# A change to a kernel

A Trainium2 kernel in Tile. Each change is traced through the code before it is run; then its result is given, and at the end why.

## The inputs

From the reference program:

~~~python
kernel_name = 'mk_adaln_d1_jaxref_r4_a8c630'
_drawn_inputs = setup_inputs
def setup_inputs(seed: int=0):
    np.random.seed(seed)
    _w = jnp.asarray
    def _L0_attn_setup():
        import jax, jax.numpy as jnp
        import numpy as np
        B, S, DIM = (2, 512, 256)
        H, DH = (16, 64)
        WIN = 128
        key = jax.random.key(seed)
        k1, k2, k3 = jax.random.split(key, 3)
        x = jax.random.normal(k1, (B, S, DIM), dtype=jnp.float32)
        Wqkv = jax.random.normal(k2, (DIM, 3 * H * DH), dtype=jnp.float32) * DIM ** (-0.5)
        Wout = jax.random.normal(k3, (H * DH, DIM), dtype=jnp.float32) * (H * DH) ** (-0.5)
        return {'x': x, 'Wqkv': Wqkv, 'Wout': Wout}
    _L0_attn_in = _L0_attn_setup()
    def _L0_ffn_setup():
        import math
        import jax, jax.numpy as jnp
        import numpy as np
        B, L, D, FF, E, K = (4, 512, 256, 1024, 8, 2)
        CAPACITY_FACTOR = 1.25
        T = B * L
        CAP = math.ceil(CAPACITY_FACTOR * T * K / E)
        key = jax.random.key(seed)
        ks = jax.random.split(key, 7)
        return {'h': jax.random.normal(ks[0], (B, L, D), dtype=jnp.float32), 'gate_w': 0.02 * jax.random.normal(ks[1], (E, D), dtype=jnp.float32), 'gate_b': jnp.zeros((E,), dtype=jnp.float32), 'W1': 0.02 * jax.random.normal(ks[2], (E, D, FF), dtype=jnp.float32), 'b1': jnp.zeros((E, FF), dtype=jnp.float32), 'W2': 0.02 * jax.random.normal(ks[3], (E, FF, D), dtype=jnp.float32), 'b2': jnp.zeros((E, D), dtype=jnp.float32)}
    _L0_ffn_in = _L0_ffn_setup()
    _L0_c = _w((lambda *s: np.random.randn(*s).astype(np.float32) * 0.05)(2, 256))
    _L0_wmod = _w((lambda *s: np.random.randn(*s).astype(np.float32) * 0.05)(256, 6 * 256) * 256 ** (-0.5))
    _d = {'L0_attn_x': _L0_attn_in['x'], 'L0_attn_Wqkv': _L0_attn_in['Wqkv'], 'L0_attn_Wout': _L0_attn_in['Wout'], 'L0_ffn_gate_w': _L0_ffn_in['gate_w'], 'L0_ffn_gate_b': _L0_ffn_in['gate_b'], 'L0_ffn_W1': _L0_ffn_in['W1'], 'L0_ffn_b1': _L0_ffn_in['b1'], 'L0_ffn_W2': _L0_ffn_in['W2'], 'L0_ffn_b2': _L0_ffn_in['b2'], 'L0_c': _L0_c, 'L0_wmod': _L0_wmod}
    _x0 = _d['L0_attn_x']
    _d['L0_attn_x'] = jax.random.normal(jax.random.fold_in(jax.random.key(seed), 1), (2, 2048, 256), dtype=_x0.dtype)
    del _x0
    return _d
def setup_inputs(seed=0):
    import zlib
    import numpy as np
    out = dict(_drawn_inputs(seed))
    spreads = {'L0_ffn_gate_b': (0.0, 0.8), 'L0_ffn_b1': (0.0, 0.8), 'L0_ffn_b2': (0.0, 0.8)}
    factors = {'L0_ffn_gate_w': 5.811, 'L0_ffn_W1': 7.522, 'L0_ffn_W2': 6.024}
    for name, (base, spread) in spreads.items():
        noise = np.random.default_rng([zlib.crc32(name.encode()), seed]).standard_normal(out[name].shape)
        drawn = base * np.exp(spread * noise) if base else spread * noise
        out[name] = jnp.asarray(drawn.astype(out[name].dtype))
    for name, factor in factors.items():
        out[name] = (out[name] * factor).astype(out[name].dtype)
    return out
~~~

## The kernel

This version passes the check below. Parts that the changes do not touch are left out, as marked.

~~~python
from contextlib import ExitStack
import concourse.bass as bass
import concourse.tile as tile
from concourse import mybir
from concourse._compat import with_exitstack
from concourse.masks import make_identity
FP = mybir.dt.float32
FR = mybir.dt.float32r
I32 = mybir.dt.int32
AF = mybir.ActivationFunctionType
ALU = mybir.AluOpType
AX = mybir.AxisListType
PSUM = bass.MemoryType.PSUM
DRAM = bass.MemoryType.DRAM
P = 128
EPS = 1e-5
MASKED = -1e30
LOG_TINY = -87.33654
BIG = 3.0e38
@with_exitstack
def adaln_block_kernel(
    ctx: ExitStack,
# ... lines 23 to 35 left out
):
    nc = tc.nc
    B, S, D = x.shape
    DH = 64
    H = wqkv.shape[1] // 3 // DH
    HD = H * DH
    E, _, FF = w1.shape
    CAP = 640
    KC = 2
    NSLOT = E * CAP
    T = B * S
    NT = T // P
    ND = D // P
    NP = H // 2
    NF = FF // P
    NB = CAP // P
    SBT = 2
    NG = NT // SBT
    GPB = S // P // SBT
    TS = SBT * P
    LOW = NB - SBT
    LATE = E * SBT * P
    QSCALE = DH ** -0.5
    ROW = D + 8
    TOK = D
    WGT = D + 2
    xf = x.rearrange("b s d -> (b s) d")
    of = out.rearrange("b s d -> (b s) d")
    dram = ctx.enter_context(tc.tile_pool(name="dram", bufs=1, space=DRAM))
    xbuf = [dram.tile([NSLOT, ROW], FP, name=f"xbuf{k}", tag=f"xbuf{k}") for k in range(KC)]
    const = ctx.enter_context(tc.tile_pool(name="const", bufs=1))
    bigw = ctx.enter_context(tc.tile_pool(name="bigw", bufs=1))
    stage = ctx.enter_context(tc.tile_pool(name="stage", bufs=2))
    ps = ctx.enter_context(tc.tile_pool(name="ps", bufs=2, space=PSUM))
    def bank(name):
        return ps.tile([P, 512], FP, tag="bank", name=name)
    ident = const.tile([P, P], FP, name="ident")
    rows = const.tile([P, B, 4, D], FP, name="rows")
    rowd = dram.tile([B, 4, D], FP, name="rowd", tag="rowd")
    b1T = const.tile([P, E * NF], FP, name="b1T")
    tri = const.tile([P, P], FP, name="tri")
    ones = const.tile([P, P], FP, name="ones")
    gwT = const.tile([P, ND, E], FP, name="gwT")
    gbias = const.tile([P, E], FP, name="gbias")
    rev = const.tile([P, E], FP, name="rev")
    pref = const.tile([P, NT + 1, KC, E], FP, name="pref")
    tokid = const.tile([P, NT], I32, name="tokid")
    eps = const.tile([P, SBT], FP, name="eps")
    mhalf = const.tile([P, SBT], FP, name="mhalf")
    xp = ctx.enter_context(tc.tile_pool(name="xp", bufs=4))
    cl = ctx.enter_context(tc.tile_pool(name="close", bufs=2))
    small = ctx.enter_context(tc.tile_pool(name="small", bufs=3))
    def split(hi, lo, raw, scale=None):
        if scale is None:
            nc.scalar.copy(hi, raw)
            nc.vector.tensor_tensor(lo, raw, hi, ALU.subtract)
        else:
            nc.scalar.mul(hi, raw, scale)
            nc.vector.scalar_tensor_tensor(lo, raw, scale, hi, ALU.mult, ALU.subtract)
    def load_split(hi, lo, src, shape, name, scale=None):
        raw = stage.tile(shape, FP, tag="raw", name=f"raw_{name}")
        nc.sync.dma_start(out=raw, in_=src)
        split(hi, lo, raw, scale)
    def load_expert(e, pool, tag):
        w = pool.tile([P, 2, ND * FF + NF * D], FR, tag=tag, name=f"we_{e}", bufs=1)
        wa = w[:, :, 0 : ND * FF].rearrange("p a (k f) -> p a k f", k=ND)
        wb = w[:, :, ND * FF :].rearrange("p a (k d) -> p a k d", k=NF)
        for i in range(2):
            s = slice(i * FF // 2, (i + 1) * FF // 2)
            load_split(
                wa[:, 0, :, s], wa[:, 1, :, s], w1[e, :, s].rearrange("(k p) f -> p k f", p=P),
                [P, ND, FF // 2], f"w1_{e}_{i}",
            )
        for i in range(2):
            s = slice(i * NF // 2, (i + 1) * NF // 2)
            load_split(
                wb[:, 0, s, :], wb[:, 1, s, :],
                w2[e, i * FF // 2 : (i + 1) * FF // 2, :].rearrange("(k p) d -> p k d", p=P),
                [P, NF // 2, D], f"w2_{e}_{i}",
            )
        return wa, wb
    attn = ExitStack()
    aw = attn.enter_context(tc.tile_pool(name="attn_w", bufs=1))
    wq = bigw.tile([P, 2, ND, 3 * HD], FR, tag="big", name="wq")
    wo = aw.tile([P, 2, NP, D], FR, name="wo")
    mask = aw.tile([P, 2, 2 * P], FP, name="mask")
    kr = aw.tile([P, 2, NP, 2 * SBT, P], FR, name="kr")
    cols = aw.tile([P, 2, ND, B], FP, name="cols")
    def load_x(g):
        xg = xp.tile([P, SBT, D], FP, tag="x", name=f"x_{g}")
        nc.sync.dma_start(
            out=xg, in_=xf[g * TS : (g + 1) * TS, :].rearrange("(t p) d -> p t d", p=P)
        )
        return xg
    xs = {}
    with tc.tile_pool(name="setup", bufs=1) as sp:
        cr = sp.tile([B * ND, P], FP, name="cr")
        nc.sync.dma_start(out=cr, in_=c.rearrange("b (k p) -> (b k) p", p=P))
        xs[0] = load_x(0)
        wm = sp.tile([P, ND, 6 * D], FP, name="wm")
        wmv = wmod.rearrange("(k p) f -> p k f", p=P)
        nc.sync.dma_start(out=wm[:, :, 0 : 2 * D], in_=wmv[:, :, 0 : 2 * D])
        gw = sp.tile([E, D], FP, name="gw")
        nc.scalar.dma_start(out=gw, in_=gate_w)
        b1r = sp.tile([E * NF, P], FP, name="b1r")
        nc.scalar.dma_start(out=b1r, in_=b1.rearrange("e (k p) -> (e k) p", p=P))
        nc.scalar.dma_start(
            out=gbias, in_=gate_b.rearrange("(a e) -> a e", a=1).to_broadcast([P, E])
        )
        make_identity(nc, ident)
        sg = sp.tile([B * ND, P], FP, name="sg")
        nc.scalar.activation(sg, cr, AF.Exp, scale=-1.0)
        nc.vector.tensor_scalar(sg, sg, 1.0, None, ALU.add)
        nc.vector.reciprocal(sg, sg)
        nc.vector.tensor_tensor(sg, sg, cr, ALU.mult)
        tp = bank("tp_c")
        nc.tensor.transpose(tp[:, 0 : B * ND], sg, ident[0 : B * ND, 0 : B * ND])
        scT = sp.tile([P, B, ND], FP, name="scT")
        nc.vector.tensor_copy(scT.rearrange("p b k -> p (b k)"), tp[:, 0 : B * ND])
        mc = bank("mod_cols")
        for m in range(2):
            for d in range(ND):
                o = (m * ND + d) * B
                for k in range(ND):
                    nc.tensor.matmul(
                        out=mc[:, o : o + B],
                        lhsT=wm[:, k, m * D + d * P : m * D + (d + 1) * P],
                        rhs=scT[:, :, k],
                        start=(k == 0),
                        stop=(k == ND - 1),
                    )
        colf = cols.rearrange("p m d b -> p (m d b)")
        nc.vector.tensor_copy(colf[:, 0 : ND * B], mc[:, 0 : ND * B])
        nc.vector.tensor_scalar(
            colf[:, ND * B : 2 * ND * B], mc[:, ND * B : 2 * ND * B], 1.0, None, ALU.add
        )
        for i in range(2):
            for j in range(3):
                f = slice(j * HD + i * HD // 2, j * HD + (i + 1) * HD // 2)
                load_split(
                    wq[:, 0, :, f], wq[:, 1, :, f], wqkv[:, f].rearrange("(k p) f -> p k f", p=P),
                    [P, ND, HD // 2], f"wq{i}_{j}", QSCALE if j == 0 else None,
                )
            if i == 0:
                nc.sync.dma_start(out=wm[:, :, 2 * D :], in_=wmv[:, :, 2 * D :])
        for i in range(2):
            s = slice(i * NP // 2, (i + 1) * NP // 2)
            load_split(
                wo[:, 0, s, :], wo[:, 1, s, :],
                wout[i * HD // 2 : (i + 1) * HD // 2, :].rearrange("(k p) d -> p k d", p=P),
                [P, NP // 2, D], f"wo{i}",
            )
        nc.gpsimd.memset(ones, 1.0)
        nc.gpsimd.affine_select(
            out=tri, in_=ones, pattern=[[1, P]], compare_op=ALU.is_gt, fill=0.0,
            base=0, channel_multiplier=-1,
        )
        zero = sp.tile([P, P], FP, name="zero")
        nc.gpsimd.memset(zero, 0.0)
        for i in range(2):
            nc.gpsimd.affine_select(
                out=mask[:, i, i * P : (i + 1) * P], in_=zero, pattern=[[1, P]],
                compare_op=ALU.is_gt, fill=MASKED, base=0, channel_multiplier=-1,
            )
            nc.gpsimd.affine_select(
                out=mask[:, i, (1 - i) * P : (2 - i) * P], in_=zero, pattern=[[-1, P]],
                compare_op=ALU.is_ge, fill=MASKED, base=0, channel_multiplier=1,
            )
        irev = sp.tile([P, E], I32, name="irev")
        nc.gpsimd.iota(irev, pattern=[[-P, E]], base=E * P, channel_multiplier=0)
        nc.vector.tensor_copy(rev, irev)
        nc.gpsimd.iota(tokid, pattern=[[P, NT]], base=0, channel_multiplier=1)
        nc.vector.memset(pref[:, 0, :, :], 0.0)
        nc.vector.memset(eps, EPS)
        nc.vector.memset(mhalf, -0.5)
        tp = bank("tp_g")
        for k in range(ND):
            nc.tensor.transpose(
                tp[:, k * E : (k + 1) * E], gw[:, k * P : (k + 1) * P], ident[0:E, 0:E]
            )
        nc.vector.tensor_copy(gwT.rearrange("p k e -> p (k e)"), tp[:, 0 : ND * E])
        tp = bank("tp_b1")
        nc.tensor.transpose(tp[:, 0 : E * NF], b1r, ident[0 : E * NF, 0 : E * NF])
        nc.vector.tensor_copy(b1T, tp[:, 0 : E * NF])
        wide4 = sp.tile([B, 4, D], FP, name="wide4")
        sgn = sp.tile([B, D], FP, name="sgn")
        mag = sp.tile([B, D], FP, name="mag")
        for g in range(2):
            mr = bank(f"mod_rows{g}")
            for k in range(ND):
                nc.tensor.matmul(
                    out=mr[0:B, :],
                    lhsT=scT[:, :, k],
                    rhs=wm[:, k, (2 + 2 * g) * D : (4 + 2 * g) * D],
                    start=(k == 0),
                    stop=(k == ND - 1),
                )
            gate, plain = (mr[0:B, 0:D], mr[0:B, D:]) if g == 0 else (mr[0:B, D:], mr[0:B, 0:D])
            nc.vector.tensor_scalar(sgn, gate, 0.0, 2.0, ALU.is_ge, ALU.mult)
            nc.vector.tensor_scalar(sgn, sgn, -1.0, None, ALU.add)
            nc.vector.tensor_tensor(mag, gate, sgn, ALU.mult)
            nc.vector.scalar_tensor_tensor(
                wide4[:, 3 * g, :], mag, 0.25, sgn, ALU.max, ALU.mult
            )
            if g == 0:
                nc.vector.tensor_copy(wide4[:, 1, :], plain)
            else:
                nc.vector.tensor_scalar(wide4[:, 2, :], plain, 1.0, None, ALU.add)
        nc.scalar.dma_start(out=rowd, in_=wide4)
        nc.scalar.dma_start(
            out=rows.rearrange("p b i d -> p (b i d)"),
            in_=rowd.rearrange("(a b) i d -> a (b i d)", a=1).to_broadcast([P, B * 4 * D]),
        )
        xs[1] = load_x(1)
        blank = stage.tile([P, ROW], FP, tag="raw", name="blank")
        nc.gpsimd.memset(blank, 0.0)
        nc.gpsimd.memset(blank[:, TOK : TOK + 1].bitcast(I32), 2 * T)
        for k in range(KC):
            nc.sync.dma_start(
                out=xbuf[k].rearrange("(p n) d -> p n d", p=P),
                in_=blank.rearrange("p (a d) -> p a d", a=1).to_broadcast(
                    [P, NSLOT // P, ROW]
                ),
            )
    wl = attn.enter_context(tc.tile_pool(name="work_late", bufs=2, reuse_waits="tile"))
    wk = attn.enter_context(tc.tile_pool(name="work", bufs=2, reuse_waits="tile"))
    psa = attn.enter_context(tc.tile_pool(name="psa", bufs=1, space=PSUM, reuse_waits="tile"))
    def norm_stats(src, name):
        mv = small.tile([P, SBT, 2], FP, tag="mv", name=f"mv_{name}")
        for t in range(SBT):
            st = small.tile([P, 6], FP, tag="st", name=f"st_{name}_{t}")
            nc.vector.bn_stats(st, src[:, t, :])
            nc.vector.bn_aggr(mv[:, t, :], st)
        ve = small.tile([P, SBT], FP, tag="ve", name=f"ve_{name}")
        nc.gpsimd.tensor_tensor(ve, mv[:, :, 1], eps, ALU.add)
        rs = small.tile([P, SBT], FP, tag="rs", name=f"rs_{name}")
        nc.gpsimd.tensor_tensor(rs, ve, mhalf, ALU.pow)
        return mv, rs
    def passes(out_, pairs, start=True, stop=True, **kw):
        last = len(pairs) - 1
        for n, ((ah, al), (bh, bl)) in enumerate(pairs):
            for i, (a, b) in enumerate(((ah, bh), (ah, bl), (al, bh))):
                nc.tensor.matmul(
                    out=out_, lhsT=a, rhs=b,
                    start=start and n == 0 and i == 0,
                    stop=stop and n == last and i == 2, **kw,
                )
    qs, vs = {}, {}
    def project(g):
        b = g // GPB
        xg = xs[g]
        mv, rs = norm_stats(xg, f"a{g}")
        yield
        z = wk.tile([P, SBT, D], FP, tag="t2", name=f"z_{g}")
        for t in range(SBT):
            nc.vector.tensor_scalar(
                z[:, t, :], xg[:, t, :], mv[:, t, 0:1], rs[:, t : t + 1],
                ALU.subtract, ALU.mult,
            )
        yield
        tp = bank(f"tp_h{g}")
# ... lines 297 to 301 left out
        hT = wk.tile([P, ND, TS], FP, tag="t2", name=f"hT_{g}")
# ... lines 303 to 307 left out
        hh = wk.tile([P, ND, TS], FR, tag="hh", name=f"hh_{g}")
        hl = wk.tile([P, ND, TS], FR, tag="hl", name=f"hl_{g}")
# ... lines 310 to 312 left out
        for p2 in range(NP // 2):
            for i in range(2):
# ... lines 315 to 324 left out
                if i == 0:
                    qh = wk.tile([P, 2, TS], FR, tag="qh", name=f"qh_{g}_{p2}", bufs=4)
                    ql = wk.tile([P, 2, TS], FR, tag="ql", name=f"ql_{g}_{p2}", bufs=4)
# ... lines 328 to 340 left out
            passes(
                pv,
                [
                    (
                        (hh[:, k, t * P : (t + 1) * P], hl[:, k, t * P : (t + 1) * P]),
                        (wq[:, 0, k, f], wq[:, 1, k, f]),
                    )
                    for k in range(ND)
                ],
            )
            v = wk.tile([P, 512], FP, tag=f"v{t}{hf}", name=f"v_{g}_{t}_{hf}", bufs=2 + t)
            nc.scalar.copy(v, pv)
            vs[g, t, hf] = v
            yield
    def key_blocks(g, t):
        own = (g % 2) * SBT + t
        before = (own - 1) % (2 * SBT)
        if before < own:
            return slice(before, own + 1), 0
        return slice(own, before + 1, before - own), 1
    pms, dens, pTs, avs = {}, {}, {}, {}
    def scores(g, hp):
        first = g % GPB == 0
        nm = f"{g}_{hp}"
        qh, ql = (a[:, hp % 2, :] for a in qs[g, hp // 2])
        sc = [psa.tile([P, SBT, 2 * P], FP, tag="sc", name=f"sc_{nm}_{h}", bufs=2) for h in range(2)]
        for t in range(SBT):
# ... lines 368 to 381 left out
        pm = wk.tile([P, 2, SBT, 2 * P], FP, tag="pm", name=f"pm_{nm}", bufs=3)
        mx = small.tile([P, 2, SBT], FP, tag="mx", name=f"mx_{nm}")
        den = small.tile([P, 2, SBT], FP, tag="den", name=f"den_{nm}", bufs=4)
# ... lines 385 to 401 left out
    def normalize(g, hp):
        pm, den = pms[g, hp], dens.pop((g, hp))
        nm = f"{g}_{hp}"
        rd = small.tile([P, 2, SBT], FP, tag="rd", name=f"rd_{nm}")
# ... lines 406 to 423 left out
    def turn(g, hp):
        pm = pms.pop((g, hp))
        first = g % GPB == 0
        nm = f"{g}_{hp}"
        _, bef = key_blocks(g, 0)
        own = 1 if first else 1 - bef
        pT = wl.tile([P, 2, 2 * TS], FP, tag="pT", name=f"pT_{nm}")
        lo = P if first else 0
        for h in range(2):
            tp = psa.tile([P, 2 * TS], FP, tag="tp", name=f"tp_{nm}_{h}", bufs=2)
# ... lines 434 to 444 left out
    def values(g, hp):
        pT = pTs.pop((g, hp))
        nm = f"{g}_{hp}"
        av = psa.tile([P, TS], FP, tag="av", name=f"av_{nm}")
        hf = hp // (NP // 2)
# ... lines 450 to 453 left out
        for n, (v, lo, hi, q0) in enumerate(parts):
# ... lines 455 to 461 left out
        ah = wl.tile([P, TS], FR, tag="ah", name=f"ah_{nm}")
        al = wl.tile([P, TS], FR, tag="al", name=f"al_{nm}")
# ... lines 464 to 467 left out
    def out_project(g, hp):
        ah, al = avs.pop((g, hp))
        if hp == 0:
            pos[g] = psa.tile([P, SBT, D], FP, tag="po", name=f"po_{g}")
        for t in range(SBT):
            s = slice(t * P, (t + 1) * P)
            passes(
                pos[g][:, t, :],
                [((ah[:, s], al[:, s]), (wo[:, 0, hp, :], wo[:, 1, hp, :]))],
                start=(hp == 0 and t == 0), stop=(hp == NP - 1), skip_group_check=True,
            )
    def close(g):
        b = g // GPB
        j0 = g * SBT
        late = g == NG - 1
        po, xg = pos.pop(g), xs.pop(g)
        def wide2(a):
            return a.rearrange("p (t d) -> p t d", t=1).to_broadcast([P, SBT, D])
        h2 = cl.tile([P, SBT, ROW], FP, tag="h2", name=f"h2_{g}")
        hd = h2[:, :, 0:D]
        nc.vector.tensor_tensor(hd, po, wide2(rows[:, b, 0, :]), ALU.mult)
        nc.vector.tensor_tensor(xg, xg, hd, ALU.add)
        nc.sync.dma_start(
            out=of[g * TS : (g + 1) * TS, :].rearrange("(t p) d -> p t d", p=P), in_=xg
        )
        mv, rs = norm_stats(xg, f"f{g}")
        yield
        for t in range(SBT):
            nc.vector.tensor_scalar(
                h2[:, t, 0:D], xg[:, t, :], mv[:, t, 0:1], rs[:, t : t + 1],
                ALU.subtract, ALU.mult,
            )
        nc.gpsimd.tensor_tensor(hd, hd, wide2(rows[:, b, 2, :]), ALU.mult)
        nc.gpsimd.tensor_tensor(hd, hd, wide2(rows[:, b, 1, :]), ALU.add)
        nc.gpsimd.memset(h2[:, :, D:ROW], 0.0)
        nc.gpsimd.tensor_copy(
            h2[:, :, TOK : TOK + 1].bitcast(I32),
            tokid[:, j0 : j0 + SBT].rearrange("p (t a) -> p t a", a=1),
        )
        yield
        tp = bank(f"tp_f{g}")
        for t in range(SBT):
            for k in range(ND):
                o = t * ND + k
                nc.tensor.transpose(tp[:, o * P : (o + 1) * P], h2[:, t, k * P : (k + 1) * P], ident)
        h2T = cl.tile([P, SBT * ND, P], FP, tag="h2T", name=f"h2T_{g}", bufs=1)
# ... lines 514 to 522 left out
        lg = small.tile([P, SBT, E], FP, tag="lg", name=f"lg_{g}")
# ... lines 524 to 527 left out
        def tile3(name):
            return small.tile([P, SBT, E], FP, tag=name, name=f"{name}_{g}", bufs=2)
        def tile2(name, n=SBT):
            return small.tile([P, n], FP, tag=name, name=f"{name}_{g}", bufs=2)
        def wide(a):
            return a.rearrange("p (t a) -> p t a", a=1).to_broadcast([P, SBT, E])
        revb = rev.rearrange("p (a e) -> p a e", a=1).to_broadcast([P, SBT, E])
# ... lines 535 to 541 left out
        oh = small.tile([P, SBT, KC, E], FP, tag="oh", name=f"oh_{g}")
        pick = small.tile([P, SBT, KC], FP, tag="pick", name=f"pick_{g}")
        for k in range(KC):
# ... lines 545 to 549 left out
            first = tile2("first")
            nc.vector.tensor_reduce(first, cand, AX.X, ALU.max)
            nc.vector.tensor_copy(pick[:, :, k], first)
            nc.vector.tensor_tensor(oh[:, :, k, :], revb, wide(first), ALU.is_equal)
            if k + 1 < KC:
                gone = tile3("gone")
                nc.vector.tensor_scalar(gone, oh[:, :, k, :], MASKED, None, ALU.mult)
                nc.vector.tensor_tensor(d, d, gone, ALU.add)
        for t in range(SBT):
            nc.vector.tensor_tensor(
                pref[:, j0 + t + 1, :, :], pref[:, j0 + t, :, :], oh[:, t, :, :], ALU.add
            )
        yield
        cnt = bank(f"cnt_{g}")
        n = SBT * KC * E
        ohf = oh.rearrange("p t k e -> p (t k e)")
        if not late:
            nc.tensor.matmul(out=cnt[:, 0:n], lhsT=tri, rhs=ohf, start=True, stop=False)
            nc.tensor.matmul(
                out=cnt[:, 0:n], lhsT=ones,
                rhs=pref[:, j0 : j0 + SBT, :, :].rearrange("p t k e -> p (t k e)"),
                start=False, stop=True,
            )
        else:
            kw = dict(skip_group_check=True)
            nc.tensor.matmul(out=cnt[:, 0:n], lhsT=tri, rhs=ohf, start=True, stop=False, **kw)
# ... lines 576 to 598 left out
        def own(lo, name):
            mine = small.tile([P, SBT * KC, E], FP, tag="mine", name=f"{name}_mine_{g}")
            nc.vector.tensor_tensor(
                mine.rearrange("p a e -> p (a e)"), cnt[:, lo : lo + n], ohf, ALU.mult
            )
            r = tile2(name, SBT * KC)
            nc.vector.tensor_reduce(r, mine, AX.X, ALU.add)
            return r
# ... lines 607 to 609 left out
        sslot = small.tile([P, SBT * KC], I32, tag="sslot", name=f"sslot_{g}")
# ... lines 611 to 647 left out
    later = []
    def advance(n):
        while later and n:
            if next(later[0], later) is later:
                later.pop(0)
            else:
                n -= 1
    NU = NG * NP
    plan = {}
    for g in range(NG):
        gen = project(g)
        if g == 0:
            for _ in range(4):
                next(gen)
            at = [0, 0, 1, 2, 3, 4, 5]
        else:
            n0 = max(NP * (g - 2) + NP - 2, 0)
            at = [n0, n0 + 1, n0 + 2, *range(n0 + 4, n0 + 12)]
        for n in at:
            plan.setdefault(n, []).append(gen)
    for u in range(NU + 4):
        g, hp = divmod(u, NP)
        if u % NP == 2 and g + 2 < NG:
            xs[g + 2] = load_x(g + 2)
        unit = scores(g, hp) if u < NU else iter(())
        next(unit, None)
        if 0 <= u - 1 < NU:
            normalize(*divmod(u - 1, NP))
        if 0 <= u - 2 < NU:
            turn(*divmod(u - 2, NP))
        next(unit, None)
        if 0 <= u - 3 < NU:
            values(*divmod(u - 3, NP))
        for gen in plan.get(u, ()):
            next(gen, None)
        if 0 <= u - 4 < NU:
            out_project(*divmod(u - 4, NP))
        advance(1)
        if u >= 4 and (u - 4) % NP == NP - 1:
            later.append(close((u - 4) // NP))
        if u == NU - NP + 5:
            experts = {0: load_expert(0, bigw, "big")}
    advance(-1)
    attn.close()
    mp = ctx.enter_context(tc.tile_pool(name="moe", bufs=2, reuse_waits="tile"))
    pm_ = ctx.enter_context(tc.tile_pool(name="pmoe", bufs=1, space=PSUM, reuse_waits="tile"))
    items = []
    for e in range(E):
        low, high, every = range(LOW), range(LOW, NB), range(NB)
# ... lines 697 to 703 left out
    NI = len(items)
    xts, xTs, hms, yps, b2s = {}, {}, {}, {}, {}
    def load_slots(q):
        e, tiles = items[q]
        xt = mp.tile([P, NB, ROW], FP, tag="xt", name=f"xt_{q}", bufs=3)
        i = 0
        while i < len(tiles):
            k, n = tiles[i]
            m = 1
            while i + m < len(tiles) and tiles[i + m] == (k, n + m) and n + m != LOW:
                m += 1
            r0 = LATE + (e * LOW + n) * P if n < LOW else (e * SBT + n - LOW) * P
            nc.sync.dma_start(
                out=xt[:, i : i + m, :],
                in_=xbuf[k][r0 : r0 + m * P, :].rearrange("(n p) d -> p n d", p=P),
            )
            i += m
        xts[q] = xt
    def turn_slots(q, n0):
        if n0 == 0:
            xTs[q] = [mp.tile([P, ND, CAP], FR, tag=f"xT{i}", name=f"xT{i}_{q}") for i in range(2)]
        m = min(2, len(items[q][1]) - n0)
        if m <= 0:
            return
        tp = bank(f"tp_x{q}_{n0}")
        tpv = tp.rearrange("p (d s) -> p d s", d=ND)
        for n in range(m):
            for d in range(ND):
                nc.tensor.transpose(
                    tpv[:, d, n * P : (n + 1) * P], xts[q][:, n0 + n, d * P : (d + 1) * P], ident
                )
        s = slice(n0 * P, (n0 + m) * P)
        split(xTs[q][0][:, :, s], xTs[q][1][:, :, s], tpv[:, :, 0 : m * P])
    def first_layer(q, f):
        e, tiles = items[q]
        wa = experts[e][0]
        xh, xl = xTs[q]
        bias = b1T[:, e * NF + f : e * NF + f + 1]
        W = len(tiles) * P
        per = CAP // W
        if f % per == 0:
            first_layer.at = [
                mp.tile([P, CAP], FR, tag=f"hm{i}", name=f"hm{i}_{q}_{f}", bufs=4) for i in range(2)
            ]
        o = (f % per) * W
        hh, hl = (a[:, o : o + W] for a in first_layer.at)
        r = mp.tile([P, CAP], FP, tag="r", name=f"r_{q}_{f}")
        nw = (W + 511) // 512
        for i in range(nw):
            s = slice(i * W // nw, (i + 1) * W // nw)
            ph = pm_.tile([P, 512], FP, tag="ph", name=f"ph_{q}_{f}_{i}", bufs=3)
            phv = ph[:, 0 : W // nw]
            passes(
                phv,
                [
                    (
                        (wa[:, 0, d, f * P : (f + 1) * P], wa[:, 1, d, f * P : (f + 1) * P]),
                        (xh[:, d, s], xl[:, d, s]),
                    )
                    for d in range(ND)
                ],
            )
            nc.scalar.activation(hh[:, s], phv, AF.Relu, bias=bias)
            nc.vector.tensor_scalar(r[:, s], phv, bias, 0.0, ALU.add, ALU.max)
        nc.gpsimd.tensor_tensor(hl, r[:, 0:W], hh, ALU.subtract)
        hms[q, f] = (hh, hl)
    def second_layer(q, f, only=None):
        e, tiles = items[q]
        wb = experts[e][1]
        hh, hl = hms[q, f]
        two = 1 if q == NI - 1 else 2
        if q not in yps:
            yps[q] = [
                pm_.tile([P, 2, D], FP, tag=f"y{i}", name=f"y{i}_{q}")
                for i in range((len(tiles) + two - 1) // two)
            ]
        for n in range(len(tiles)):
            if only is not None and n != only:
                continue
            s = slice(n * P, (n + 1) * P)
            passes(
                yps[q][n // two][:, n % two, :],
                [((hh[:, s], hl[:, s]), (wb[:, 0, f, :], wb[:, 1, f, :]))],
                start=(f == 0 and n % two == 0), stop=(f == NF - 1), skip_group_check=True,
            )
    def scale_of(q, n):
        k = items[q][1][n][0]
        gw_ = mp.tile([P, D], FP, tag="gw", name=f"gw_{q}_{n}")
        wt = xts[q][:, n, WGT + 2 * k : WGT + 2 * k + 2]
        nc.scalar.mul(gw_, rows[:, 0, 3, :], wt[:, 0:1])
        nc.vector.scalar_tensor_tensor(gw_, rows[:, 1, 3, :], wt[:, 1:2], gw_, ALU.mult, ALU.add)
        return gw_
    def results(q, n0, m, scales=None):
        e, tiles = items[q]
        two = 1 if q == NI - 1 else 2
        ys = mp.tile([P, 2, D], FP, tag="ys", name=f"ys_{q}_{n0}", bufs=4)
        nc.vector.tensor_tensor(
            ys[:, 0:m, :], yps[q][n0 // two][:, 0:m, :],
            b2s[e].rearrange("p (a d) -> p a d", a=1).to_broadcast([P, m, D]), ALU.add,
        )
        for i in range(m):
            n = n0 + i
            gw_ = scales[n] if scales else scale_of(q, n)
            nc.vector.tensor_tensor(ys[:, i, :], ys[:, i, :], gw_, ALU.mult)
            nc.gpsimd.indirect_dma_start(
                out=of,
                out_offset=bass.IndirectOffsetOnAxis(
                    ap=xts[q][:, n, TOK : TOK + 1].bitcast(I32), axis=0
                ),
                in_=ys[:, i, :],
                in_offset=None,
                bounds_check=T - 1,
                oob_is_err=False,
                compute_op=ALU.add,
            )
    LAG = 2
    load_slots(0)
    load_slots(1)
    for n0 in range(0, NB, 2):
        turn_slots(0, n0)
    for v in range(NI * NF + LAG):
        q, f = divmod(v, NF)
        if q < NI:
            e = items[q][0]
            new = q == 0 or items[q - 1][0] != e
            if new and f == 0:
                b2s[e] = mp.tile([P, D], FP, tag="b2", name=f"b2_{e}")
                nc.scalar.dma_start(out=b2s[e], in_=b2[e : e + 1, :].to_broadcast([P, D]))
            if new and f == 1 and e + 1 < E:
                experts[e + 1] = load_expert(
                    e + 1, *((bigw, "big") if e % 2 else (mp, "odd"))
                )
            first_layer(q, f)
            if f in (4, 5, 6) and q + 1 < NI:
                turn_slots(q + 1, 2 * (f - 4))
        if v >= LAG:
            q2, f2 = divmod(v - LAG, NF)
            m2 = len(items[q2][1])
            if q2 < NI - 1:
                second_layer(q2, f2)
                if f2 == NF - 1:
                    for n0 in range(0, m2, 2):
                        results(q2, n0, min(2, m2 - n0))
                    if q2 + 2 < NI:
                        load_slots(q2 + 2)
    q = NI - 1
    scales = [scale_of(q, n) for n in range(len(items[q][1]))]
    for n in range(len(items[q][1])):
        for f in range(NF):
            second_layer(q, f, n)
        results(q, n, 1, scales)
_INS = [
    "L0_attn_x", "L0_attn_Wqkv", "L0_attn_Wout", "L0_ffn_gate_w", "L0_ffn_gate_b", "L0_ffn_W1",
    "L0_ffn_b1", "L0_ffn_W2", "L0_ffn_b2", "L0_c", "L0_wmod",
]
def kernel(**inputs):
# ... lines 860 to 864 left out
    for name in _INS:
        a = _np.ascontiguousarray(inputs[name])
        arrays[f"in_{name}_dram"] = a
        args.append(
            nc.dram_tensor(f"in_{name}_dram", a.shape, mybir.dt.from_np(a.dtype), kind="ExternalInput").ap()
        )
    shape = arrays["in_L0_attn_x_dram"].shape
    args.append(nc.dram_tensor("out_0_dram", shape, FP, kind="ExternalOutput").ap())
# ... lines 873 to 877 left out
~~~

## The check

Each version is built for the chip and then run in the instruction-level simulator with its race detector on. The run must end, and the outputs must be finite and agree with the reference within bounds. A version can fail by a data race, a semaphore race, a deadlock, NaN or inf, wrong values, a read of memory that it has not written, or a refusal by the build. The simulator fills memory that was never written with NaN and refuses most reads of bytes that still belong to an earlier tile. Tile gives a tile its slot at its first write; tiles of one tag take their slots in the order in which the code first writes them, while other ready work may be reordered; a deadlock over slots is found when the kernel is built.

## Change 1, to the kernel above

~~~diff
--- before.py
+++ after.py
@@ -92,8 +92,8 @@
         else:
             nc.scalar.mul(hi, raw, scale)
             nc.vector.scalar_tensor_tensor(lo, raw, scale, hi, ALU.mult, ALU.subtract)
-    def load_split(hi, lo, src, shape, name, scale=None):
-        raw = stage.tile(shape, FP, tag="raw", name=f"raw_{name}")
+    def load_split(hi, lo, src, shape, name, scale=None, pool=stage):
+        raw = pool.tile(shape, FP, tag="raw", name=f"raw_{name}", bufs=2)
         nc.sync.dma_start(out=raw, in_=src)
         split(hi, lo, raw, scale)
     def load_expert(e, pool, tag):
@@ -127,137 +127,6 @@
             out=xg, in_=xf[g * TS : (g + 1) * TS, :].rearrange("(t p) d -> p t d", p=P)
         )
         return xg
-    xs = {}
-    with tc.tile_pool(name="setup", bufs=1) as sp:
-        cr = sp.tile([B * ND, P], FP, name="cr")
-        nc.sync.dma_start(out=cr, in_=c.rearrange("b (k p) -> (b k) p", p=P))
-        xs[0] = load_x(0)
-        wm = sp.tile([P, ND, 6 * D], FP, name="wm")
-        wmv = wmod.rearrange("(k p) f -> p k f", p=P)
-        nc.sync.dma_start(out=wm[:, :, 0 : 2 * D], in_=wmv[:, :, 0 : 2 * D])
-        gw = sp.tile([E, D], FP, name="gw")
-        nc.scalar.dma_start(out=gw, in_=gate_w)
-        b1r = sp.tile([E * NF, P], FP, name="b1r")
-        nc.scalar.dma_start(out=b1r, in_=b1.rearrange("e (k p) -> (e k) p", p=P))
-        nc.scalar.dma_start(
-            out=gbias, in_=gate_b.rearrange("(a e) -> a e", a=1).to_broadcast([P, E])
-        )
-        make_identity(nc, ident)
-        sg = sp.tile([B * ND, P], FP, name="sg")
-        nc.scalar.activation(sg, cr, AF.Exp, scale=-1.0)
-        nc.vector.tensor_scalar(sg, sg, 1.0, None, ALU.add)
-        nc.vector.reciprocal(sg, sg)
-        nc.vector.tensor_tensor(sg, sg, cr, ALU.mult)
-        tp = bank("tp_c")
-        nc.tensor.transpose(tp[:, 0 : B * ND], sg, ident[0 : B * ND, 0 : B * ND])
-        scT = sp.tile([P, B, ND], FP, name="scT")
-        nc.vector.tensor_copy(scT.rearrange("p b k -> p (b k)"), tp[:, 0 : B * ND])
-        mc = bank("mod_cols")
-        for m in range(2):
-            for d in range(ND):
-                o = (m * ND + d) * B
-                for k in range(ND):
-                    nc.tensor.matmul(
-                        out=mc[:, o : o + B],
-                        lhsT=wm[:, k, m * D + d * P : m * D + (d + 1) * P],
-                        rhs=scT[:, :, k],
-                        start=(k == 0),
-                        stop=(k == ND - 1),
-                    )
-        colf = cols.rearrange("p m d b -> p (m d b)")
-        nc.vector.tensor_copy(colf[:, 0 : ND * B], mc[:, 0 : ND * B])
-        nc.vector.tensor_scalar(
-            colf[:, ND * B : 2 * ND * B], mc[:, ND * B : 2 * ND * B], 1.0, None, ALU.add
-        )
-        for i in range(2):
-            for j in range(3):
-                f = slice(j * HD + i * HD // 2, j * HD + (i + 1) * HD // 2)
-                load_split(
-                    wq[:, 0, :, f], wq[:, 1, :, f], wqkv[:, f].rearrange("(k p) f -> p k f", p=P),
-                    [P, ND, HD // 2], f"wq{i}_{j}", QSCALE if j == 0 else None,
-                )
-            if i == 0:
-                nc.sync.dma_start(out=wm[:, :, 2 * D :], in_=wmv[:, :, 2 * D :])
-        for i in range(2):
-            s = slice(i * NP // 2, (i + 1) * NP // 2)
-            load_split(
-                wo[:, 0, s, :], wo[:, 1, s, :],
-                wout[i * HD // 2 : (i + 1) * HD // 2, :].rearrange("(k p) d -> p k d", p=P),
-                [P, NP // 2, D], f"wo{i}",
-            )
-        nc.gpsimd.memset(ones, 1.0)
-        nc.gpsimd.affine_select(
-            out=tri, in_=ones, pattern=[[1, P]], compare_op=ALU.is_gt, fill=0.0,
-            base=0, channel_multiplier=-1,
-        )
-        zero = sp.tile([P, P], FP, name="zero")
-        nc.gpsimd.memset(zero, 0.0)
-        for i in range(2):
-            nc.gpsimd.affine_select(
-                out=mask[:, i, i * P : (i + 1) * P], in_=zero, pattern=[[1, P]],
-                compare_op=ALU.is_gt, fill=MASKED, base=0, channel_multiplier=-1,
-            )
-            nc.gpsimd.affine_select(
-                out=mask[:, i, (1 - i) * P : (2 - i) * P], in_=zero, pattern=[[-1, P]],
-                compare_op=ALU.is_ge, fill=MASKED, base=0, channel_multiplier=1,
-            )
-        irev = sp.tile([P, E], I32, name="irev")
-        nc.gpsimd.iota(irev, pattern=[[-P, E]], base=E * P, channel_multiplier=0)
-        nc.vector.tensor_copy(rev, irev)
-        nc.gpsimd.iota(tokid, pattern=[[P, NT]], base=0, channel_multiplier=1)
-        nc.vector.memset(pref[:, 0, :, :], 0.0)
-        nc.vector.memset(eps, EPS)
-        nc.vector.memset(mhalf, -0.5)
-        tp = bank("tp_g")
-        for k in range(ND):
-            nc.tensor.transpose(
-                tp[:, k * E : (k + 1) * E], gw[:, k * P : (k + 1) * P], ident[0:E, 0:E]
-            )
-        nc.vector.tensor_copy(gwT.rearrange("p k e -> p (k e)"), tp[:, 0 : ND * E])
-        tp = bank("tp_b1")
-        nc.tensor.transpose(tp[:, 0 : E * NF], b1r, ident[0 : E * NF, 0 : E * NF])
-        nc.vector.tensor_copy(b1T, tp[:, 0 : E * NF])
-        wide4 = sp.tile([B, 4, D], FP, name="wide4")
-        sgn = sp.tile([B, D], FP, name="sgn")
-        mag = sp.tile([B, D], FP, name="mag")
-        for g in range(2):
-            mr = bank(f"mod_rows{g}")
-            for k in range(ND):
-                nc.tensor.matmul(
-                    out=mr[0:B, :],
-                    lhsT=scT[:, :, k],
-                    rhs=wm[:, k, (2 + 2 * g) * D : (4 + 2 * g) * D],
-                    start=(k == 0),
-                    stop=(k == ND - 1),
-                )
-            gate, plain = (mr[0:B, 0:D], mr[0:B, D:]) if g == 0 else (mr[0:B, D:], mr[0:B, 0:D])
-            nc.vector.tensor_scalar(sgn, gate, 0.0, 2.0, ALU.is_ge, ALU.mult)
-            nc.vector.tensor_scalar(sgn, sgn, -1.0, None, ALU.add)
-            nc.vector.tensor_tensor(mag, gate, sgn, ALU.mult)
-            nc.vector.scalar_tensor_tensor(
-                wide4[:, 3 * g, :], mag, 0.25, sgn, ALU.max, ALU.mult
-            )
-            if g == 0:
-                nc.vector.tensor_copy(wide4[:, 1, :], plain)
-            else:
-                nc.vector.tensor_scalar(wide4[:, 2, :], plain, 1.0, None, ALU.add)
-        nc.scalar.dma_start(out=rowd, in_=wide4)
-        nc.scalar.dma_start(
-            out=rows.rearrange("p b i d -> p (b i d)"),
-            in_=rowd.rearrange("(a b) i d -> a (b i d)", a=1).to_broadcast([P, B * 4 * D]),
-        )
-        xs[1] = load_x(1)
-        blank = stage.tile([P, ROW], FP, tag="raw", name="blank")
-        nc.gpsimd.memset(blank, 0.0)
-        nc.gpsimd.memset(blank[:, TOK : TOK + 1].bitcast(I32), 2 * T)
-        for k in range(KC):
-            nc.sync.dma_start(
-                out=xbuf[k].rearrange("(p n) d -> p n d", p=P),
-                in_=blank.rearrange("p (a d) -> p a d", a=1).to_broadcast(
-                    [P, NSLOT // P, ROW]
-                ),
-            )
-    wl = attn.enter_context(tc.tile_pool(name="work_late", bufs=2, reuse_waits="tile"))
     wk = attn.enter_context(tc.tile_pool(name="work", bufs=2, reuse_waits="tile"))
     psa = attn.enter_context(tc.tile_pool(name="psa", bufs=1, space=PSUM, reuse_waits="tile"))
     def norm_stats(src, name):
@@ -280,7 +149,7 @@
                     start=start and n == 0 and i == 0,
                     stop=stop and n == last and i == 2, **kw,
                 )
-    qs, vs = {}, {}
+    qs, vs, xs = {}, {}, {}
     def project(g):
         b = g // GPB
         xg = xs[g]
@@ -348,10 +217,145 @@
                     for k in range(ND)
                 ],
             )
-            v = wk.tile([P, 512], FP, tag=f"v{t}{hf}", name=f"v_{g}_{t}_{hf}", bufs=2 + t)
+            v = wl.tile([P, 512], FP, tag=f"v{t}{hf}", name=f"v_{g}_{t}_{hf}", bufs=2 + t)
             nc.scalar.copy(v, pv)
             vs[g, t, hf] = v
             yield
+    first = project(0)
+    with tc.tile_pool(name="setup", bufs=1) as sp:
+        cr = sp.tile([B * ND, P], FP, name="cr")
+        nc.sync.dma_start(out=cr, in_=c.rearrange("b (k p) -> (b k) p", p=P))
+        xs[0] = load_x(0)
+        next(first)
+        wm = sp.tile([P, ND, 6 * D], FP, name="wm")
+        wmv = wmod.rearrange("(k p) f -> p k f", p=P)
+        nc.sync.dma_start(out=wm[:, :, 0 : 2 * D], in_=wmv[:, :, 0 : 2 * D])
+        gw = sp.tile([E, D], FP, name="gw")
+        nc.scalar.dma_start(out=gw, in_=gate_w)
+        b1r = sp.tile([E * NF, P], FP, name="b1r")
+        nc.scalar.dma_start(out=b1r, in_=b1.rearrange("e (k p) -> (e k) p", p=P))
+        nc.scalar.dma_start(
+            out=gbias, in_=gate_b.rearrange("(a e) -> a e", a=1).to_broadcast([P, E])
+        )
+        make_identity(nc, ident)
+        nc.gpsimd.memset(ones, 1.0)
+        nc.gpsimd.affine_select(
+            out=tri, in_=ones, pattern=[[1, P]], compare_op=ALU.is_gt, fill=0.0,
+            base=0, channel_multiplier=-1,
+        )
+        zero = sp.tile([P, P], FP, name="zero")
+        nc.gpsimd.memset(zero, 0.0)
+        for i in range(2):
+            nc.gpsimd.affine_select(
+                out=mask[:, i, i * P : (i + 1) * P], in_=zero, pattern=[[1, P]],
+                compare_op=ALU.is_gt, fill=MASKED, base=0, channel_multiplier=-1,
+            )
+            nc.gpsimd.affine_select(
+                out=mask[:, i, (1 - i) * P : (2 - i) * P], in_=zero, pattern=[[-1, P]],
+                compare_op=ALU.is_ge, fill=MASKED, base=0, channel_multiplier=1,
+            )
+        irev = sp.tile([P, E], I32, name="irev")
+        nc.gpsimd.iota(irev, pattern=[[-P, E]], base=E * P, channel_multiplier=0)
+        nc.vector.tensor_copy(rev, irev)
+        nc.gpsimd.iota(tokid, pattern=[[P, NT]], base=0, channel_multiplier=1)
+        nc.vector.memset(pref[:, 0, :, :], 0.0)
+        nc.vector.memset(eps, EPS)
+        nc.vector.memset(mhalf, -0.5)
+        sg = sp.tile([B * ND, P], FP, name="sg")
+        nc.scalar.activation(sg, cr, AF.Exp, scale=-1.0)
+        nc.vector.tensor_scalar(sg, sg, 1.0, None, ALU.add)
+        nc.vector.reciprocal(sg, sg)
+        nc.vector.tensor_tensor(sg, sg, cr, ALU.mult)
+        tp = bank("tp_c")
+        nc.tensor.transpose(tp[:, 0 : B * ND], sg, ident[0 : B * ND, 0 : B * ND])
+        scT = sp.tile([P, B, ND], FP, name="scT")
+        nc.vector.tensor_copy(scT.rearrange("p b k -> p (b k)"), tp[:, 0 : B * ND])
+        mc = bank("mod_cols")
+        for m in range(2):
+            for d in range(ND):
+                o = (m * ND + d) * B
+                for k in range(ND):
+                    nc.tensor.matmul(
+                        out=mc[:, o : o + B],
+                        lhsT=wm[:, k, m * D + d * P : m * D + (d + 1) * P],
+                        rhs=scT[:, :, k],
+                        start=(k == 0),
+                        stop=(k == ND - 1),
+                    )
+        colf = cols.rearrange("p m d b -> p (m d b)")
+        nc.vector.tensor_copy(colf[:, 0 : ND * B], mc[:, 0 : ND * B])
+        nc.vector.tensor_scalar(
+            colf[:, ND * B : 2 * ND * B], mc[:, ND * B : 2 * ND * B], 1.0, None, ALU.add
+        )
+        next(first)
+        next(first)
+        for i in range(2):
+            for j in range(3):
+                f = slice(j * HD + i * HD // 2, j * HD + (i + 1) * HD // 2)
+                load_split(
+                    wq[:, 0, :, f], wq[:, 1, :, f], wqkv[:, f].rearrange("(k p) f -> p k f", p=P),
+                    [P, ND, HD // 2], f"wq{i}_{j}", QSCALE if j == 0 else None,
+                    pool=sp if (3 * i + j) % 2 else stage,
+                )
+        nc.sync.dma_start(out=wm[:, :, 2 * D :], in_=wmv[:, :, 2 * D :])
+        for i in range(2):
+            s = slice(i * NP // 2, (i + 1) * NP // 2)
+            load_split(
+                wo[:, 0, s, :], wo[:, 1, s, :],
+                wout[i * HD // 2 : (i + 1) * HD // 2, :].rearrange("(k p) d -> p k d", p=P),
+                [P, NP // 2, D], f"wo{i}", pool=stage if i else sp,
+            )
+        next(first)
+        tp = bank("tp_g")
+        for k in range(ND):
+            nc.tensor.transpose(
+                tp[:, k * E : (k + 1) * E], gw[:, k * P : (k + 1) * P], ident[0:E, 0:E]
+            )
+        nc.vector.tensor_copy(gwT.rearrange("p k e -> p (k e)"), tp[:, 0 : ND * E])
+        tp = bank("tp_b1")
+        nc.tensor.transpose(tp[:, 0 : E * NF], b1r, ident[0 : E * NF, 0 : E * NF])
+        nc.vector.tensor_copy(b1T, tp[:, 0 : E * NF])
+        wide4 = sp.tile([B, 4, D], FP, name="wide4")
+        sgn = sp.tile([B, D], FP, name="sgn")
+        mag = sp.tile([B, D], FP, name="mag")
+        for g in range(2):
+            mr = bank(f"mod_rows{g}")
+            for k in range(ND):
+                nc.tensor.matmul(
+                    out=mr[0:B, :],
+                    lhsT=scT[:, :, k],
+                    rhs=wm[:, k, (2 + 2 * g) * D : (4 + 2 * g) * D],
+                    start=(k == 0),
+                    stop=(k == ND - 1),
+                )
+            gate, plain = (mr[0:B, 0:D], mr[0:B, D:]) if g == 0 else (mr[0:B, D:], mr[0:B, 0:D])
+            nc.vector.tensor_scalar(sgn, gate, 0.0, 2.0, ALU.is_ge, ALU.mult)
+            nc.vector.tensor_scalar(sgn, sgn, -1.0, None, ALU.add)
+            nc.vector.tensor_tensor(mag, gate, sgn, ALU.mult)
+            nc.vector.scalar_tensor_tensor(
+                wide4[:, 3 * g, :], mag, 0.25, sgn, ALU.max, ALU.mult
+            )
+            if g == 0:
+                nc.vector.tensor_copy(wide4[:, 1, :], plain)
+            else:
+                nc.vector.tensor_scalar(wide4[:, 2, :], plain, 1.0, None, ALU.add)
+        nc.scalar.dma_start(out=rowd, in_=wide4)
+        nc.scalar.dma_start(
+            out=rows.rearrange("p b i d -> p (b i d)"),
+            in_=rowd.rearrange("(a b) i d -> a (b i d)", a=1).to_broadcast([P, B * 4 * D]),
+        )
+        xs[1] = load_x(1)
+        blank = stage.tile([P, ROW], FP, tag="raw", name="blank")
+        nc.gpsimd.memset(blank, 0.0)
+        nc.gpsimd.memset(blank[:, TOK : TOK + 1].bitcast(I32), 2 * T)
+        for k in range(KC):
+            nc.sync.dma_start(
+                out=xbuf[k].rearrange("(p n) d -> p n d", p=P),
+                in_=blank.rearrange("p (a d) -> p a d", a=1).to_broadcast(
+                    [P, NSLOT // P, ROW]
+                ),
+            )
+    wl = attn.enter_context(tc.tile_pool(name="work_late", bufs=2, reuse_waits="tile"))
     def key_blocks(g, t):
         own = (g % 2) * SBT + t
         before = (own - 1) % (2 * SBT)
@@ -480,6 +484,8 @@
         b = g // GPB
         j0 = g * SBT
         late = g == NG - 1
+        last = g >= NG - 2
+        adder = nc.vector if last else nc.gpsimd
         po, xg = pos.pop(g), xs.pop(g)
         def wide2(a):
             return a.rearrange("p (t d) -> p t d", t=1).to_broadcast([P, SBT, D])
@@ -497,8 +503,8 @@
                 h2[:, t, 0:D], xg[:, t, :], mv[:, t, 0:1], rs[:, t : t + 1],
                 ALU.subtract, ALU.mult,
             )
-        nc.gpsimd.tensor_tensor(hd, hd, wide2(rows[:, b, 2, :]), ALU.mult)
-        nc.gpsimd.tensor_tensor(hd, hd, wide2(rows[:, b, 1, :]), ALU.add)
+        adder.tensor_tensor(hd, hd, wide2(rows[:, b, 2, :]), ALU.mult)
+        adder.tensor_tensor(hd, hd, wide2(rows[:, b, 1, :]), ALU.add)
         nc.gpsimd.memset(h2[:, :, D:ROW], 0.0)
         nc.gpsimd.tensor_copy(
             h2[:, :, TOK : TOK + 1].bitcast(I32),
@@ -560,6 +566,8 @@
                 pref[:, j0 + t + 1, :, :], pref[:, j0 + t, :, :], oh[:, t, :, :], ALU.add
             )
         yield
+        if not last:
+            yield
         cnt = bank(f"cnt_{g}")
         n = SBT * KC * E
         ohf = oh.rearrange("p t k e -> p (t k e)")
@@ -655,15 +663,10 @@
     NU = NG * NP
     plan = {}
     for g in range(NG):
-        gen = project(g)
-        if g == 0:
-            for _ in range(4):
-                next(gen)
-            at = [0, 0, 1, 2, 3, 4, 5]
-        else:
-            n0 = max(NP * (g - 2) + NP - 2, 0)
-            at = [n0, n0 + 1, n0 + 2, *range(n0 + 4, n0 + 12)]
-        for n in at:
+        gen = project(g) if g else first
+        n0 = g * NP
+        at = [n0 - 6, n0 - 5, n0 - 3, n0 - 2] if g else []
+        for n in at + [max(n0 - 1, 0), n0, *range(n0 + 1, n0 + 6)]:
             plan.setdefault(n, []).append(gen)
     for u in range(NU + 4):
         g, hp = divmod(u, NP)
@@ -682,7 +685,7 @@
             next(gen, None)
         if 0 <= u - 4 < NU:
             out_project(*divmod(u - 4, NP))
-        advance(1)
+        advance(2 if u == NU - 4 else 1)
         if u >= 4 and (u - 4) % NP == NP - 1:
             later.append(close((u - 4) // NP))
         if u == NU - NP + 5:
@@ -823,6 +826,15 @@
         turn_slots(0, n0)
     for v in range(NI * NF + LAG):
         q, f = divmod(v, NF)
+        q2, f2 = divmod(v - LAG, NF)
+        m2 = len(items[q2][1])
+        ends = f2 == NF - 1 and q2 < NI - 1
+        if v >= LAG and ends:
+            second_layer(q2, f2)
+            for n0 in range(0, m2, 2):
+                results(q2, n0, min(2, m2 - n0))
+            if q2 + 2 < NI:
+                load_slots(q2 + 2)
         if q < NI:
             e = items[q][0]
             new = q == 0 or items[q - 1][0] != e
@@ -836,16 +848,8 @@
             first_layer(q, f)
             if f in (4, 5, 6) and q + 1 < NI:
                 turn_slots(q + 1, 2 * (f - 4))
-        if v >= LAG:
-            q2, f2 = divmod(v - LAG, NF)
-            m2 = len(items[q2][1])
-            if q2 < NI - 1:
-                second_layer(q2, f2)
-                if f2 == NF - 1:
-                    for n0 in range(0, m2, 2):
-                        results(q2, n0, min(2, m2 - n0))
-                    if q2 + 2 < NI:
-                        load_slots(q2 + 2)
+        if v >= LAG and q2 < NI - 1 and not ends:
+            second_layer(q2, f2)
     q = NI - 1
     scales = [scale_of(q, n) for n in range(len(items[q][1]))]
     for n in range(len(items[q][1])):
~~~

### Trace

1. The diff, hunk by hunk.
   - `load_split` gains `pool=stage`; its tile has tag "raw" and `bufs=2`.
   - The setup block leaves its place ahead of `wk`, and so does the opening of `wl`.
   - `xs` is created beside `qs, vs`.
   - V tiles move from `wk` to `wl`.
   - The setup block returns after `project`, now with five additions: `first = project(0)`, `next(first)` after `xs[0]`, two after `colf`, one after `wo`, and a "raw" tag in `sp`. The gpsimd constants sit ahead of `sg`. `wl` opens after it.
   - `close`: `adder` is the vector engine for the last two groups, plus one extra yield for the others.
   - `plan`: new trip numbers. `advance(2)` applies at u = NU-4.
   - MoE loop: the second layer with f2 = NF-1, its results and `load_slots` go ahead of `first_layer`.

2. `load_split`. The stage pool already has bufs=2, so `load_expert` keeps two raw slots. In setup, wq trips 3*i+j = 0,2,4 use stage and 1,3,5 use `sp`. The `wo` raws use `sp`, then stage. A wq raw is 2*512*4 = 4096 bytes per partition and a `wo` raw is 4*256*4 = 4096. The growth in `sp` is 8 KiB. `wk` now coexists with `sp`; the total is not formed here.

3. Names at the moved call. `project(0)` is a generator, so nothing of it runs at `first = project(0)`. `xs` exists by then, and `load_x` sets `xs[0]` before the first `next`. `wk`, `psa` and `norm_stats` are all defined above. Does a body reach `wl` before it exists? The schedule has 4+7 = 11 trips per group and the V part is the tail of each `p2` pass in the generator. The old code ran four trips before its loop. Part of `project` is left out, so the exact segment of each V tile is not visible; nothing printed puts a V tile within the first four.

4. The first `next(first)`. It runs `xg = xs[g]` and `mv, rs = norm_stats(xg, f"a{g}")` up to the first `yield`. `bn_stats` and `bn_aggr` read xg, which the DMA of `load_x(0)` writes, and fill `mv` for t = 0 and 1. Both are vector instructions with SBUF operands.
   The next line is `nc.gpsimd.tensor_tensor(ve, mv[:, :, 1], eps, ALU.add)`, which reads `eps`, [P, 2] fp32. After it comes `nc.gpsimd.tensor_tensor(rs, ve, mhalf, ALU.pow)`, which reads `mhalf`.

5. Who writes `eps` and `mhalf` before that? At `const` they are only declared: `eps = const.tile([P, SBT], FP, name="eps")`. A declaration writes nothing and does not even give a slot. The only writers printed are `nc.vector.memset(eps, EPS)` and `nc.vector.memset(mhalf, -0.5)`. In the new text they stand after `make_identity`, the masks, `irev` and `tokid`, all below `next(first)`. In the old text every `next(gen)` for g = 0 ran after the whole setup block, so both memsets came first.
   Could a left-out line write them? The first segment of `project` is printed whole up to its yield, and `norm_stats` is printed whole. The left-out head lines 23 to 35 come before the tiles exist.

6. Could reordering help? Dependencies follow the traced order. With the read traced first and the memset second, the memset is a write after a read and must follow it. No read-after-write edge runs from the memset to the add. So the gpsimd add meets `eps` with no earlier write on any schedule. On a simulator that fills unwritten memory with NaN this is a read of never-written bytes. Whether the build or the simulator objects first, the complaint concerns an unwritten tile. If it ran on, `rs` would be NaN and would spread through z.

7. Remaining setup reads. The second `next` reads `rs` for `z`. The third transposes with `ident`, written by `make_identity` above. The third is also where `cols` would be used; `colf` is written before it. The fourth follows all wq splits, so `wq` is written before the projection. `wm[:, :, 2 * D :]` is loaded before `mod_rows`. `gwT`, `b1T` and `rows` are written in setup before `close` reads them. Only `eps` and `mhalf` are out of order.

8. `plan`. For g = 1, n0 = 8 and the trips are 2, 3, 5, 6, 7, 8, 9..13, eleven in all. `xs[1]` comes from setup. For g = 2 the first trip is u = 10, and `load_x(2)` is issued at u = 2. For g = 15, n0 = 120: first trip 114, load at u = 106. Five segments precede `scores(g, 0)` and seven precede `scores(g, 2)`; g = 0 has four, then seven. Can a `kr` slot be overwritten while the prior group still needs it? Segment 4 runs at n0-2, after `scores(g-1, 6)` is traced, and segment 5 after `scores(g-1, 7)`. The low head pairs those segments would touch are already read in the traced order, so Tile orders the write after. The kr writes themselves are in left-out lines.

9. `close`. `adder` = vector reads `hd` and `rows`, both SBUF fp32 starting at partition 0, and writes SBUF: legal operands. `last` is local there and does not touch the `last` inside `passes`. The extra yield lengthens each non-last close by one; `advance(1)` per unit gives eight per group against five or so printed yields, and `advance(-1)` drains the rest. `tile2("first")` assigns a local, so the outer generator `first` survives.

10. MoE loop. At v = 0, divmod(-2, 8) = (-1, 6): `items[-1]` is valid, and `v >= LAG` blocks the work. At v = 9, q2 = 0 and f2 = 7: `second_layer(0, 7)` reads `hms[0, 7]`, written at v = 7. `results` and `load_slots(2)` then run before `first_layer(1, 1)`. `xt` has three slots and `xts[0]` is last used in `results`. `load_expert` at f = 1 now follows the last reader of the older weights in traced order. At the last trip q2 = NI-1, so `ends` is false and nothing runs. This hunk closes.

11. Weighing. The read of `eps` and then `mhalf` by the first `norm_stats` precedes their only writers on every schedule, and it is met among the first gpsimd instructions. NaN would be only its consequence. A build refusal over an unwritten tile is the nearest rival label, and space in `sp` plus `wk` is a lesser doubt. The forecast is a read of never-written memory.

Verdict before the run: it reads memory that it has not written, or goes out of bounds (chance of passing: 3 in 100).

### Result

The version read memory that it had not written, or went out of bounds.

~~~text
RuntimeError: Attempt to read data for sbuf tensor eps_82 (id: 16) accessed memory that's uninitialized
~~~

## Trying a fix

Steps 4 to 6 found this fault. `eps_82` (id: 16) is the `eps` tile that `norm_stats` adds, under the moved `next(first)`, before its memset. `mhalf` has the same slip and the message never reaches it. Both memsets must precede that call.

~~~diff
--- before.py
+++ after.py
@@ -227,4 +227,6 @@
         nc.sync.dma_start(out=cr, in_=c.rearrange("b (k p) -> (b k) p", p=P))
         xs[0] = load_x(0)
+        nc.vector.memset(eps, EPS)
+        nc.vector.memset(mhalf, -0.5)
         next(first)
         wm = sp.tile([P, ND, 6 * D], FP, name="wm")
@@ -260,6 +262,4 @@
         nc.gpsimd.iota(tokid, pattern=[[P, NT]], base=0, channel_multiplier=1)
         nc.vector.memset(pref[:, 0, :, :], 0.0)
-        nc.vector.memset(eps, EPS)
-        nc.vector.memset(mhalf, -0.5)
         sg = sp.tile([B * ND, P], FP, name="sg")
         nc.scalar.activation(sg, cr, AF.Exp, scale=-1.0)
~~~

Both memsets are now traced before the first `norm_stats`, so Tile makes the gpsimd add and pow wait for them. No tile is added, so the space that already built stays the same. `ident`, `cols` and `wq` are written before the trips that likely use them. The remaining doubt is a second fault in the new `plan`, `close` or expert loop, which the early stop could have hidden; their printed orders hold. Chance of passing: 90 in 100.

The patched version passed the check.

The pass confirms that the reads of `eps` and `mhalf` now follow their memsets; the patched version was not run on a chip. It cures the fault: only the two memsets move up, and the early `next(first)` stays, so no part of the change is given up. The new `plan`, `close` and expert-loop hunks ran only together and are not proven one by one. No other printed place needed mending to pass this check.

## Why change 1 failed

Tile orders two accesses to the same bytes, at least one of them a write, as the code issues them, so a memset issued after a read is held behind it and cannot feed it. Before the change, the four early `next(gen)` calls came after the whole setup block, and that protected `norm_stats`. On a chip, group 0 would take whatever SBUF held as epsilon and exponent, so `rs` and everything scaled by it could be wrong; that was not run.

The trace in hindsight. The forecast was right. Steps 5 and 6 decided it: step 5 asked who writes the two constants before the first `next(first)`, and step 6 showed that reordering cannot supply the write.

Step 9 is false in "five or so printed yields": the printed lines of `close` hold four, counting the new one, and further ones may lie in left-out lines. Step 7 is false in naming `close` as the reader of `b1T`: the printed reader is `first_layer`, which also comes after setup.

Steps 3, 7 and 8 rest partly on left-out lines of `project`. The doubts on space, on `wl` and on the new trip numbers are settled for this check by the patched version, which keeps those parts.

To carry over. When a generator's step, or any other code that reads tiles, is moved up, list each tile that it and its helpers read, and check that a write of the bytes read is issued above the read; a tile declared earlier is not yet written.
